# A change to a kernel

A Trainium2 kernel in Tile. Each change is traced through the code before it is run; then its result is given, and at the end why.

## The kernel

This version passes the check below.

~~~python
from contextlib import ExitStack
import concourse.bass as bass
import concourse.tile as tile
from concourse import mybir
from concourse._compat import with_exitstack
from concourse.masks import make_identity, make_upper_triangular
F32 = mybir.dt.float32
I32 = mybir.dt.int32
AF = mybir.ActivationFunctionType
ALU = mybir.AluOpType
AX = mybir.AxisListType
P = 128
EPS = 1e-5
@with_exitstack
def tile_linear_attention_block(
    ctx: ExitStack,
    tc: tile.TileContext,
    x: bass.AP,
    ln_g: bass.AP,
    ln_b: bass.AP,
    w_qkv: bass.AP,
    b_qkv: bass.AP,
    w_gate: bass.AP,
    b_gate: bass.AP,
    w_proj: bass.AP,
    b_proj: bass.AP,
    u1: bass.AP,
    v1: bass.AP,
    b1: bass.AP,
    u2: bass.AP,
    v2: bass.AP,
    b2: bass.AP,
    out: bass.AP,
):
    nc = tc.nc
    B, T, D = x.shape
    DH = 32
    H = D // DH
    NK = D // P
    HG = P // DH
    FF = v1.shape[1]
    NF = FF // P
    R = u1.shape[1]
    NJ = 4
    BT = NJ * P
    NC = B * T // P
    NBLK = NC // NJ
    SEQ = T // P
    assert D == 512 and R == P and T % BT == 0
    xf = x.flatten_outer_dims()
    of = out.flatten_outer_dims()
    const = ctx.enter_context(tc.tile_pool(name="const", bufs=1))
    xp = ctx.enter_context(tc.tile_pool(name="xp", bufs=17))
    work = ctx.enter_context(tc.tile_pool(name="work", bufs=1))
    psum = ctx.enter_context(tc.tile_pool(name="psum", bufs=1, space=bass.MemoryType.PSUM))
    dram = ctx.enter_context(tc.tile_pool(name="dram", bufs=1, space=bass.MemoryType.DRAM))
    def bank(name):
        return psum.tile([P, 512], F32, tag="bank", bufs=6, name=name)
    x_of = {}
    def load_x(c):
        t = xp.tile([P, D], F32, tag="x", name=f"x_{c}")
        nc.sync.dma_start(t, xf[bass.ts(c, P), :])
        x_of[c] = t
    def columns(src, n, name, queue):
        t = const.tile([P, n], F32, tag=name, name=name)
        queue.dma_start(t, src.rearrange("(k p) -> p k", p=P))
        return t
    def weights(src, name, cols=1):
        k, n = src.shape[0] // P, src.shape[1]
        t = const.tile([P, k, n], F32, tag=name, name=name)
        step = max(1, k // 4)
        pieces = []
        for m in range(cols):
            at = slice(m * n // cols, (m + 1) * n // cols)
            for c in range(0, k, step):
                pieces.append(
                    lambda c=c, at=at: nc.sync.dma_start(
                        t[:, c : c + step, at],
                        src[c * P : (c + step) * P, at].rearrange("(k p) n -> p k n", p=P),
                    )
                )
        return t, pieces
    def load(pieces):
        for piece in pieces:
            piece()
    def row(src, tag, bufs, name, queue):
        t = work.tile([1, D], F32, tag=tag, bufs=bufs, name=name)
        queue.dma_start(t, src.unsqueeze(0))
        return t
    load_x(0)
    bg_one = row(b_gate, "a", 4, "bg_one", nc.scalar)
    bp_one = row(b_proj, "oT", 1, "bp_one", nc.scalar)
    b2_one = row(b2, "pT", 1, "b2_one", nc.scalar)
    b_col = columns(ln_b, NK, "b_col", nc.scalar)
    g_col = columns(ln_g, NK, "g_col", nc.scalar)
    wg, pieces = weights(w_gate, "wg")
    load(pieces)
    for c in range(1, NJ):
        load_x(c)
    wqkv, pieces = weights(w_qkv, "wqkv", cols=3)
    load(pieces[:NK])
    bqkv_one = [row(b_qkv[bass.ts(n, D)], "a", 4, f"bqkv_one_{n}", nc.sync) for n in range(3)]
    load(pieces[NK:])
    load_x(NJ)
    wp, pieces = weights(w_proj, "wp")
    load(pieces)
    load_x(NJ + 1)
    b1_col = columns(b1, NF, "b1_col", nc.sync)
    u1_sb, pieces = weights(u1, "u1_sb")
    load(pieces)
    v1_sb, pieces = weights(v1, "v1_sb")
    load(pieces)
    u2_sb, pieces = weights(u2, "u2_sb")
    load(pieces)
    v2_sb, pieces = weights(v2, "v2_sb")
    load(pieces)
    ident = const.tile([P, P], F32, tag="ident", name="ident")
    make_identity(nc, ident)
    causal = const.tile([P, P], F32, tag="causal", name="causal")
    make_upper_triangular(nc, causal, val=1.0, diag=True)
    own_head = const.tile([P, P], F32, tag="own_head", name="own_head")
    nc.gpsimd.memset(own_head, 0.0)
    for r in range(HG):
        nc.gpsimd.memset(own_head[r * DH : (r + 1) * DH, r * DH : (r + 1) * DH], 1.0)
    keep = const.tile([P, NK, P + 1], F32, tag="keep", name="keep")
    nc.gpsimd.memset(keep, 1.0)
    nc.gpsimd.memset(keep[:, :, 0:1], 0.0)
    eps_col = const.tile([P, 1], F32, tag="eps_col", name="eps_col")
    nc.gpsimd.memset(eps_col, EPS)
    first_root = const.tile([P, 1], F32, tag="first_root", name="first_root")
    nc.scalar.activation(first_root, eps_col, AF.Sqrt)
    def new_moments(name):
        return work.tile([P, NJ, nc.vector.BN_AGGR_DIM], F32, tag="mv", bufs=5, name=name)
    def moments(src, mv, j):
        st = work.tile([P, nc.vector.BN_STATS_DIM], F32, tag="st", bufs=3, name="st")
        nc.vector.bn_stats(st, src)
        nc.vector.bn_aggr(mv[:, j, :], st)
    def inverse_deviation(var, tag, name):
        n = var.shape[-1]
        sd = work.tile([P, NJ], F32, tag="sd", bufs=2, name=f"sd_{name}")
        nc.scalar.activation(sd[:, 0:n], var, AF.Sqrt, bias=eps_col)
        rs = work.tile([P, NJ], F32, tag=tag, bufs=5, name=f"{tag}_{name}")
        nc.vector.reciprocal(rs[:, 0:n], sd[:, 0:n])
        return rs[:, 0:n]
    def inverse_deviation_by_steps(var, tag, name):
        n = var.shape[-1]
        v = work.tile([P, NJ], F32, tag="newton_v", name=f"newton_v_{name}")[:, 0:n]
        nc.gpsimd.tensor_scalar_add(v, var, EPS)
        rs = work.tile([P, NJ], F32, tag=tag, bufs=5, name=f"{tag}_{name}")[:, 0:n]
        nc.gpsimd.tensor_scalar(
            rs.bitcast(I32), v.bitcast(I32), -0.5, float(0x5F3759DF), ALU.mult, ALU.add
        )
        t = work.tile([P, NJ], F32, tag="newton_t", name=f"newton_t_{name}")[:, 0:n]
        for _ in range(3):
            nc.gpsimd.tensor_mul(t, rs, rs)
            nc.gpsimd.tensor_mul(t, t, v)
            nc.gpsimd.tensor_scalar(t, t, -0.5, 1.5, ALU.mult, ALU.add)
            nc.gpsimd.tensor_mul(rs, rs, t)
        return rs
    def normalizer(mean, rs, name, engine):
        n = rs.shape[-1]
        shift = work.tile([P, NJ], F32, tag="shift", bufs=6, name=f"shift_{name}")[:, 0:n]
        engine.tensor_mul(shift, mean, rs)
        engine.tensor_scalar_mul(shift, shift, -1.0)
        return rs, shift
    def normalized(src, norm, j, name):
        t = work.tile([P, D], F32, tag="xn", bufs=2, name=name)
        rs, shift = norm
        nc.scalar.activation(
            t, src, AF.Identity, scale=rs[:, j : j + 1], bias=shift[:, j : j + 1]
        )
        return t
    def features_first(src, name):
        ps = bank(name)
        for k in range(NK):
            nc.tensor.transpose(ps[:, bass.ts(k, P)], src[:, bass.ts(k, P)], ident)
        return ps.rearrange("p (g t) -> p g t", t=P)
    NQ = P // DH
    def blocks(src, name):
        st = work.tile([P, NQ, NK, DH], F32, tag="blocks", bufs=3, name=f"blocks_{name}")
        nc.vector.transpose(
            st.rearrange("p j k t -> p k j t"), src.rearrange("p (k j m) -> p k j m", k=NK, m=DH)
        )
        return st
    back = []
    def transfers_back():
        while back:
            back.pop(0)()
    def turned_in_quarters(src, to, name):
        st = blocks(src, name)
        dr = dram.tile([P, NQ, P], F32, tag="dr", bufs=6, name=f"dr_{name}")
        nc.sync.dma_start(dr, st.rearrange("p j k t -> p j (k t)"))
        transfers_back()
        def read():
            for i in range(NQ):
                nc.sync.dma_start(
                    to[:, i].rearrange("p k t -> p (k t)"),
                    dr[i * DH : (i + 1) * DH].rearrange("m j f -> j m f"),
                )
        back.append(read)
    def turned(src, to, name):
        st = blocks(src, name)
        dr = dram.tile([DH, NQ, NK, NQ, DH], F32, tag="drn", bufs=2, name=f"drn_{name}")
        for i in range(NQ):
            nc.sync.dma_start(
                dr[:, :, :, i, :].rearrange("m j k t -> m (j k) t"),
                st[i * DH : (i + 1) * DH].rearrange("m j k t -> m (j k) t"),
            )
        transfers_back()
        back.append(
            lambda: nc.sync.dma_start(
                to.rearrange("p k t -> p (k t)"), dr.rearrange("m j k i t -> j m (k i t)")
            )
        )
    first_norm = {}
    def first_norm_factors(chunks, mv):
        at = slice(chunks[0] % NJ, chunks[-1] % NJ + 1)
        name = str(chunks[0])
        inverse, engine = inverse_deviation_by_steps, nc.gpsimd
        if chunks[0] < NJ:
            inverse, engine = inverse_deviation, nc.vector
        rs = inverse(mv[:, at, 1], "rs_o", name)
        norm = normalizer(mv[:, at, 0], rs, f"o{name}", engine)
        inner = work.tile([P, NJ], F32, tag="inner", bufs=2, name=f"inner_{name}")
        inner = inner[:, 0 : len(chunks)]
        engine.tensor_mul(inner, mv[:, at, 1], rs)
        engine.tensor_mul(inner, inner, rs)
        scale = inverse(inner, "scale", name)
        for n, c in enumerate(chunks):
            first_norm[c] = norm, n, scale[:, n : n + 1]
    xlT_of = {}
    def normalize_chunk(c):
        norm, n, _ = first_norm[c]
        xl = normalized(x_of[c], norm, n, f"xl_{c}")
        t = work.tile([P, NK, P], F32, tag="xlT", bufs=NJ, name=f"xlT_{c}")
        xlT_of[c] = t
        if c < NJ:
            nc.scalar.copy(t, features_first(xl, f"ps_xl_{c}"))
        else:
            turned(xl, t, f"xl_{c}")
    def project(c, w, col, name):
        ps = bank(name)
        for k in range(NK):
            nc.tensor.matmul(
                ps,
                xlT_of[c][:, k, :],
                w[:, k, col : col + D],
                start=(k == 0),
                stop=(k == NK - 1),
            )
        return ps
    def temp(name):
        return work.tile([P, D], F32, tag="tmp", bufs=2, name=name)
    def gate_of(c):
        ps = project(c, wg, 0, f"ps_g_{c}")
        gate = work.tile([P, D], F32, tag="gate", bufs=NJ, name=f"gate_{c}")
        nc.vector.tensor_add(gate, ps, bg_row)
        return gate
    def sigmoid_of(c, gate):
        total = work.tile([P, 1], F32, tag="total", bufs=NJ, name=f"total_{c}")
        nc.scalar.activation(gate, gate, AF.Sigmoid, accum_out=total)
        rg = work.tile([P, 1], F32, tag="rg", bufs=NJ, name=f"rg_{c}")
        return total, rg
    def gate_factor(total, rg):
        nc.vector.tensor_scalar(rg, total, 1.0 / D, EPS, ALU.mult, ALU.add)
        nc.vector.reciprocal(rg, rg)
    def squares_of(c, n, gate, rg):
        ps = project(c, wqkv, n * D, f"ps_qk_{c}_{n}")
        t = temp(f"qk_{c}_{n}")
        nc.vector.scalar_tensor_tensor(
            t, ps, first_norm[c][2], bqkv_row[:, n * D : (n + 1) * D], ALU.mult, ALU.add
        )
        nc.vector.scalar_tensor_tensor(t, t, 0.0, gate, ALU.max, ALU.mult)
        sq = work.tile([P, D], F32, tag="qk"[n], bufs=2, name=f"{'qk'[n]}_{c}")
        nc.scalar.activation(sq, t, AF.Square, scale=rg)
        if n == 0:
            nc.scalar.activation(sq, sq, AF.Identity, bias=eps_col)
        return sq
    def values_of(c):
        scale = first_norm[c][2]
        ps = project(c, wqkv, 2 * D, f"ps_v_{c}")
        v = work.tile([P, D], F32, tag="v", bufs=2, name=f"v_{c}")
        nc.vector.scalar_tensor_tensor(
            v, ps, scale, bqkv_row[:, 2 * D : 3 * D], ALU.mult, ALU.add
        )
        return v
    state = {"S": None, "sums": None, "bank": None}
    def turn_queries(c, q):
        qT = work.tile([P, NQ, NK, DH], F32, tag="qT", bufs=2, name=f"qT_{c}")
        turned_in_quarters(q, qT, f"q_{c}")
        return qT
    def turn_keys(c, k):
        t = work.tile([P, NQ, NK, DH], F32, tag="kq", name=f"kq_{c}")
        turned_in_quarters(k, t, f"k_{c}")
        nc.gpsimd.tensor_scalar_add(k, k, EPS)
        return t
    def sums_of(c, kq, qT):
        kT = work.tile([P, NK, P + 1], F32, tag="kT", bufs=2, name=f"kT_{c}")
        if c % SEQ == 0:
            nc.gpsimd.memset(kT[:, :, 0:1], 0.0)
        else:
            nc.gpsimd.tensor_copy(kT[:, :, 0:1], state["sums"][:, :, P : P + 1])
        nc.scalar.activation(
            kT[:, :, 1 : P + 1].rearrange("p k (i t) -> p k i t", t=DH),
            kq.rearrange("p i k t -> p k i t"),
            AF.Identity,
            bias=eps_col,
        )
        sums = work.tile([P, NK, P + 1], F32, tag="sums", bufs=2, name=f"sums_{c}")
        flat = "p g t -> p (g t)"
        nc.vector.tensor_tensor_scan(
            sums.rearrange(flat),
            keep.rearrange(flat),
            kT.rearrange(flat),
            0.0,
            ALU.mult,
            ALU.add,
        )
        state["sums"] = sums
        qs = work.tile([P, NK, P], F32, tag="qsum", name=f"qsum_{c}")
        nc.gpsimd.tensor_mul(
            qs.rearrange("p k (i t) -> p k i t", t=DH),
            qT.rearrange("p i k t -> p k i t"),
            sums[:, :, 1 : P + 1].rearrange("p k (i t) -> p k i t", t=DH),
        )
        return kT, qs
    def scores_of(c, qT, kT):
        ps = [bank(f"ps_a_{c}_{r}") for r in range(HG)]
        for g in range(NK):
            for r in range(HG):
                rows = slice(r * DH, (r + 1) * DH)
                nc.tensor.matmul(
                    ps[r][:, bass.ts(g, P)],
                    kT[rows, g, 1 : P + 1],
                    qT[rows, :, g, :],
                    start=True,
                    stop=True,
                )
        scores = []
        for r in range(HG):
            a = work.tile([P, NK, P], F32, tag="a", bufs=4, name=f"a_{c}_{r}")
            nc.vector.tensor_tensor(
                a,
                ps[r].rearrange("p (g t) -> p g t", t=P),
                causal.unsqueeze(1).to_broadcast([P, NK, P]),
                ALU.mult,
            )
            scores.append(a)
        return scores
    def inverse_denominators(c, qs):
        back = work.tile([P, H, DH], F32, tag="back", name=f"back_{c}")
        nc.vector.transpose(back.rearrange("p n d -> p (n d)"), qs.rearrange("p g t -> p (g t)"))
        den = work.tile([P, H], F32, tag="den", bufs=2, name=f"den_{c}")
        nc.vector.reduce_sum(den, back, axis=AX.X)
        nc.vector.tensor_scalar_add(den, den, EPS)
        nc.vector.reciprocal(den, den)
        inv = work.tile([P, NK, P], F32, tag="inv", bufs=2, name=f"inv_{c}")
        nc.vector.transpose(
            inv.rearrange("p g t -> p (g t)"), den.unsqueeze(2).to_broadcast([P, H, DH])
        )
        return inv
    def weighted(c, scores, qT, k, v, inv):
        S = state["S"]
        first = c % SEQ == 0
        num = bank(f"ps_n_{c}")
        if not first:
            for g in range(NK):
                nc.tensor.matmul(
                    num[:, bass.ts(g, P)],
                    S[:, g, :],
                    qT[:, :, g, :],
                    start=(g == 0),
                    stop=False,
                    skip_group_check=True,
                )
        for g in range(NK):
            for r in range(HG):
                h = g * HG + r
                nc.tensor.matmul(
                    num[r * DH : (r + 1) * DH, bass.ts(g, P)],
                    v[:, h * DH : (h + 1) * DH],
                    scores[r][:, g, :],
                    start=first and g == 0,
                    stop=True,
                    skip_group_check=True,
                )
        oT = work.tile([P, NK, P], F32, tag="oT", name=f"oT_{c}")
        nc.vector.tensor_tensor(oT, num.rearrange("p (g t) -> p g t", t=P), inv, ALU.mult)
        if c % SEQ != SEQ - 1:
            if first:
                state["bank"] = psum.tile([P, 512], F32, tag="S", name=f"ps_S_{c}")
            for g in range(NK):
                nc.tensor.matmul(
                    state["bank"][:, bass.ts(g, P)],
                    k[:, bass.ts(g, P)],
                    v[:, bass.ts(g, P)],
                    start=first and g == 0,
                    stop=True,
                    skip_group_check=True,
                )
            new = work.tile([P, NK, P], F32, tag="S", bufs=2, name=f"S_{c}")
            nc.vector.tensor_tensor(
                new,
                state["bank"].rearrange("p (g e) -> p g e", e=P),
                own_head.unsqueeze(1).to_broadcast([P, NK, P]),
                ALU.mult,
            )
            state["S"] = new
        return oT
    def project_out(c, oT, mv):
        ps = bank(f"ps_p_{c}")
        for g in range(NK):
            nc.tensor.matmul(ps, oT[:, g, :], wp[:, g, :], start=(g == 0), stop=(g == NK - 1))
        xt = x_of[c]
        nc.vector.tensor_add(xt, ps, xt)
        moments(xt, mv, c % NJ)
    x2T_of = {}
    def second_norm(b, chunks, mv):
        at = slice(chunks[0] % NJ, chunks[-1] % NJ + 1)
        name = str(chunks[0])
        rs = inverse_deviation_by_steps(mv[:, at, 1], "rs_f", name)
        norm = normalizer(mv[:, at, 0], rs, f"f{name}", nc.gpsimd)
        def normalize(n, c):
            if b not in x2T_of:
                x2T_of[b] = work.tile([P, NJ, NQ, NK, DH], F32, tag="x2T", name=f"x2T_{b}")
            xt = x_of[c]
            x2 = normalized(xt, norm, n, f"x2_{c}")
            nc.gpsimd.tensor_add(xt, xt, b2_row)
            to = x2T_of[b][:, c % NJ]
            def turn():
                if c == NC - 1:
                    nc.scalar.copy(
                        to.rearrange("p i k t -> p k i t"),
                        features_first(x2, f"ps_x2_{c}").rearrange("p k (i t) -> p k i t", t=DH),
                    )
                else:
                    turned_in_quarters(x2, to, f"x2_{c}")
            return turn
        return [lambda n=n, c=c: normalize(n, c) for n, c in enumerate(chunks)]
    def feed_forward(b):
        x2T = x2T_of.pop(b)
        held = {"h": {}}
        def down():
            ps = bank(f"ps_P_{b}")
            for k in range(NK):
                nc.tensor.matmul(
                    ps,
                    u1_sb[:, k, :],
                    x2T[:, :, :, k, :].rearrange("p j i t -> p (j i) t"),
                    start=(k == 0),
                    stop=(k == NK - 1),
                )
            held["p"] = work.tile([P, BT], F32, tag="pT", name=f"pT_{b}")
            nc.vector.tensor_copy(held["p"], ps)
            held["q"] = psum.tile([P, BT], F32, tag="acc", name=f"ps_Q_{b}")
        def hidden(f):
            ps = bank(f"ps_h_{b}_{f}")
            nc.tensor.matmul(ps, v1_sb[:, 0, bass.ts(f, P)], held["p"], start=True, stop=True)
            h = work.tile([P, BT], F32, tag="h", bufs=3, name=f"h_{b}_{f}")
            nc.scalar.activation(h, ps, AF.Gelu_apprx_tanh, bias=b1_col[:, f : f + 1])
            held["h"][f] = h
        def gather(f):
            nc.tensor.matmul(
                held["q"], u2_sb[:, f, :], held["h"].pop(f), start=(f == 0), stop=(f == NF - 1)
            )
        def both(f):
            if f < NF:
                hidden(f)
            if f >= 2:
                gather(f - 2)
            if f == NF + 1:
                held["qs"] = work.tile([P, BT], F32, tag="qs", name=f"qs_{b}")
                nc.vector.tensor_copy(held["qs"], held["q"])
        def up(j):
            c = b * NJ + j
            ps = bank(f"ps_u_{c}")
            nc.tensor.matmul(ps, held["qs"][:, bass.ts(j, P)], v2_sb[:, 0, :], start=True, stop=True)
            xt = x_of.pop(c)
            nc.vector.tensor_add(xt, ps, xt)
            nc.sync.dma_start(of[bass.ts(c, P), :], xt)
        return (
            [down]
            + [lambda f=f: both(f) for f in range(NF + 2)]
            + [lambda j=j: up(j) for j in range(NJ)]
        )
    rest = []
    def pump(n):
        for _ in range(min(n, len(rest))):
            rest.pop(0)()
    ones = keep[:, 0, 1 : P + 1]
    bg_row = const.tile([P, D], F32, tag="bg_row", name="bg_row")
    bqkv_row = const.tile([P, 3 * D], F32, tag="bqkv_row", name="bqkv_row")
    bp_row = const.tile([P, D], F32, tag="bp_row", name="bp_row")
    b2_row = const.tile([P, D], F32, tag="b2_row", name="b2_row")
    def spread(to, one, name):
        ps = bank(name)
        nc.tensor.matmul(ps, ones[0:1, :], one, start=True, stop=True)
        nc.scalar.copy(to, ps)
    offsets = {}
    def offset_terms(n):
        cols = slice(n * D, (n + 1) * D)
        t = offsets[n] = temp(f"offset_{n}")
        nc.vector.tensor_scalar_mul(t, wqkv[:, 0, cols], b_col[:, 0:1])
        for k in range(1, NK):
            nc.vector.scalar_tensor_tensor(
                t, wqkv[:, k, cols], b_col[:, k : k + 1], t, ALU.mult, ALU.add
            )
        nc.vector.tensor_add(t[0:1, :], t[0:1, :], bqkv_one[n])
    def gain_in_weights(n, k):
        cols = slice(n * D, (n + 1) * D)
        nc.scalar.activation(wqkv[:, k, cols], wqkv[:, k, cols], AF.Copy, scale=g_col[:, k : k + 1])
    def offset_sum(n):
        cols = slice(n * D, (n + 1) * D)
        ps = bank(f"ps_b_{n}")
        nc.tensor.matmul(ps, ones, offsets.pop(n), start=True, stop=True)
        nc.scalar.copy(bqkv_row[:, cols], ps)
    ctx.enter_context(tc.manual_schedule())
    mv = new_moments("mv_0")
    gates = {}
    moments(x_of[0], mv, 0)
    first_norm_factors([0], mv)
    spread(bg_row, bg_one, "ps_bg")
    normalize_chunk(0)
    for c in range(1, NJ):
        moments(x_of[c], mv, c)
    first_norm_factors(range(1, NJ), mv)
    normalize_chunk(1)
    spread(bp_row, bp_one, "ps_bp")
    spread(b2_row, b2_one, "ps_b2")
    gates[0] = [gate_of(0)]
    normalize_chunk(2)
    offset_terms(0)
    gates[1] = [gate_of(1)]
    normalize_chunk(3)
    for k in range(NK):
        gain_in_weights(0, k)
    gates[2] = [gate_of(2)]
    for c in range(3):
        gates[c] += sigmoid_of(c, gates[c][0])
        gate_factor(*gates[c][1:])
    offset_terms(1)
    gates[3] = [gate_of(3)]
    offset_sum(0)
    offset_terms(2)
    for k in range(NK):
        gain_in_weights(1, k)
    gates[3] += sigmoid_of(3, gates[3][0])
    gate_factor(*gates[3][1:])
    mv_first = mv_second = None
    ready = None
    waiting = []
    def spare():
        return waiting.pop(0)() if waiting else (lambda: None)
    for c in range(NC + 1):
        b, j = divmod(c, NJ)
        e = c - 1
        live = c < NC
        turn = lambda: None
        if live:
            if NJ <= c + 1 < NC:
                normalize_chunk(c + 1)
            if c not in gates:
                gates[c] = [gate_of(c)]
                gates[c] += sigmoid_of(c, gates[c][0])
        if ready is not None:
            q_, k_, v_, qT, kT, qs = ready
            nc.gpsimd.tensor_add(x_of[e], x_of[e], bp_row)
        if live:
            gate, total, rg = gates.pop(c)
            if c >= NJ:
                gate_factor(total, rg)
            turn = spare()
            q = squares_of(c, 0, gate, rg)
            turn()
            q_turned = turn_queries(c, q)
            if c == 0:
                offset_sum(1)
                offset_sum(2)
                for g in range(NK):
                    gain_in_weights(2, g)
            k = squares_of(c, 1, gate, rg)
        if ready is not None:
            scores = scores_of(e, qT, kT)
            inv = inverse_denominators(e, qs)
        if live:
            kq = turn_keys(c, k)
            spare()()
            transfers_back()
            pump(1)
            v = values_of(c)
            if c == 0:
                mv_first = new_moments("mv_1")
                moments(x_of[NJ], mv_first, 0)
            n = c + NJ + 1
            if n < NC:
                if n % NJ == 0:
                    mv_first = new_moments(f"mv_{n // NJ}")
                moments(x_of[n], mv_first, n % NJ)
                if n % NJ == NJ - 1:
                    first_norm_factors(range(n + 1 - NJ, n + 1), mv_first)
            if c + 6 < NC:
                load_x(c + 6)
        else:
            pump(3)
            spare()()
            transfers_back()
        if ready is not None:
            if e % NJ == 0:
                mv_second = new_moments(f"mv2_{e // NJ}")
            oT = weighted(e, scores, qT, k_, v_, inv)
            if not live:
                pump(1)
            project_out(e, oT, mv_second)
            if e // NJ == NBLK - 1:
                waiting += second_norm(NBLK - 1, [e], mv_second)
            elif j == 0:
                waiting += second_norm(b - 1, range(c - NJ, c), mv_second)
            if not live:
                pump(4)
                turn = spare()
                pump(2)
                turn()
        pump(3)
        if live:
            kT, qs = sums_of(c, kq, q_turned)
            ready = q, k, v, q_turned, kT, qs
        if j == 2 and c > NJ:
            rest += feed_forward(b - 1)
            pump(3)
        else:
            pump((1, 2, 3, 1)[j])
    rest += feed_forward(NBLK - 1)
    pump(len(rest))
_INS = [
    "L0_attn_x",
    "L0_attn_ln_g",
    "L0_attn_ln_b",
    "L0_attn_W_qkv",
    "L0_attn_b_qkv",
    "L0_attn_W_gate",
    "L0_attn_b_gate",
    "L0_attn_W_proj",
    "L0_attn_b_proj",
    "L0_ffn_U1",
    "L0_ffn_V1",
    "L0_ffn_b1",
    "L0_ffn_U2",
    "L0_ffn_V2",
    "L0_ffn_b2",
]
_OUTS = [((4, 2048, 512), "float32")]
def kernel(**inputs):
    import numpy as _np
    import concourse.bacc as _bacc
    import concourse.tile as _tile
    from concourse import mybir as _mybir
    from concourse.bass_utils import run_bass_kernel_spmd as _run
    nc = _bacc.Bacc("TRN2", target_bir_lowering=False, num_devices=1)
    arrays, args = {}, []
    for name in _INS:
        a = _np.ascontiguousarray(inputs[name])
        arrays[f"in_{name}_dram"] = a
        args.append(
            nc.dram_tensor(
                f"in_{name}_dram", a.shape, _mybir.dt.from_np(a.dtype), kind="ExternalInput"
            ).ap()
        )
    for i, (shape, dtype) in enumerate(_OUTS):
        dt = _mybir.dt.from_np(_np.dtype(dtype))
        args.append(nc.dram_tensor(f"out_{i}_dram", shape, dt, kind="ExternalOutput").ap())
    with _tile.TileContext(nc) as tc:
        tile_linear_attention_block(tc, *args)
    r = _run(nc, [arrays], core_ids=[0])
    got = tuple(r.results[0][f"out_{i}_dram"] for i in range(len(_OUTS)))
    return got[0]
~~~

## The check

Each version is built for the chip and then run in the instruction-level simulator with its race detector on. The run must end, and the outputs must be finite and agree with the reference within bounds. A version can fail by a data race, a semaphore race, a deadlock, NaN or inf, wrong values, a read of memory that it has not written, or a refusal by the build. The simulator fills memory that was never written with NaN and refuses most reads of bytes that still belong to an earlier tile. Tile gives a tile its slot at its first write; tiles of one tag take their slots in the order in which the code first writes them, while other ready work may be reordered; a deadlock over slots is found when the kernel is built. The race detector takes semaphore waits and drains, with what follows from them, as order. Queue order serves between TensorE's matmuls and transposes, except in the row-tile case below; on another engine it does not order a compute instruction's write after an earlier compute instruction's read, whatever the distance. It also counts as data races, when nothing orders them, two engines on one PSUM bank and 32-partition quadrant, reads included; two matmuls from different row tiles of one tiling mode into one bank and quadrant; and two Pool instructions in which different Q7 cores both read or both write the same 16 partitions, the cores being counted from each operand's start partition. A wait on an engine's compute instruction covers its earlier compute instructions. Most reads of SBUF or PSUM bytes last written under another tensor's name are refused, padding included.

## Change 1, to the kernel above

~~~diff
--- before.py
+++ after.py
@@ -280,10 +280,11 @@
         scale = first_norm[c][2]
         ps = project(c, wqkv, 2 * D, f"ps_v_{c}")
         v = work.tile([P, D], F32, tag="v", bufs=2, name=f"v_{c}")
-        nc.vector.scalar_tensor_tensor(
-            v, ps, scale, bqkv_row[:, 2 * D : 3 * D], ALU.mult, ALU.add
-        )
-        return v
+        def evict():
+            nc.vector.scalar_tensor_tensor(
+                v, ps, scale, bqkv_row[:, 2 * D : 3 * D], ALU.mult, ALU.add
+            )
+        return v, evict
     state = {"S": None, "sums": None, "bank": None}
     def turn_queries(c, q):
         qT = work.tile([P, NQ, NK, DH], F32, tag="qT", bufs=2, name=f"qT_{c}")
@@ -497,9 +498,9 @@
         nc.tensor.matmul(ps, ones[0:1, :], one, start=True, stop=True)
         nc.scalar.copy(to, ps)
     offsets = {}
-    def offset_terms(n):
+    def offset_terms(n, tag, bufs):
         cols = slice(n * D, (n + 1) * D)
-        t = offsets[n] = temp(f"offset_{n}")
+        t = offsets[n] = work.tile([P, D], F32, tag=tag, bufs=bufs, name=f"offset_{n}")
         nc.vector.tensor_scalar_mul(t, wqkv[:, 0, cols], b_col[:, 0:1])
         for k in range(1, NK):
             nc.vector.scalar_tensor_tensor(
@@ -520,84 +521,93 @@
     moments(x_of[0], mv, 0)
     first_norm_factors([0], mv)
     spread(bg_row, bg_one, "ps_bg")
+    spread(bp_row, bp_one, "ps_bp")
     normalize_chunk(0)
     for c in range(1, NJ):
         moments(x_of[c], mv, c)
     first_norm_factors(range(1, NJ), mv)
+    gates[0] = [gate_of(0)]
     normalize_chunk(1)
-    spread(bp_row, bp_one, "ps_bp")
-    spread(b2_row, b2_one, "ps_b2")
-    gates[0] = [gate_of(0)]
+    offset_terms(0, "inv", 2)
+    gates[1] = [gate_of(1)]
     normalize_chunk(2)
-    offset_terms(0)
-    gates[1] = [gate_of(1)]
+    for k in range(NK):
+        gain_in_weights(0, k)
+    for c in range(2):
+        gates[c] += sigmoid_of(c, gates[c][0])
+        gate_factor(*gates[c][1:])
+    offset_terms(1, "inv", 2)
     normalize_chunk(3)
     for k in range(NK):
-        gain_in_weights(0, k)
-    gates[2] = [gate_of(2)]
-    for c in range(3):
-        gates[c] += sigmoid_of(c, gates[c][0])
-        gate_factor(*gates[c][1:])
-    offset_terms(1)
-    gates[3] = [gate_of(3)]
+        gain_in_weights(1, k)
     offset_sum(0)
-    offset_terms(2)
-    for k in range(NK):
-        gain_in_weights(1, k)
-    gates[3] += sigmoid_of(3, gates[3][0])
-    gate_factor(*gates[3][1:])
     mv_first = mv_second = None
     ready = None
     waiting = []
+    EARLY = NJ + 3
     def spare():
         return waiting.pop(0)() if waiting else (lambda: None)
+    def gate_in_step(c):
+        if c < NC and c not in gates:
+            gates[c] = [gate_of(c)]
+            gates[c] += sigmoid_of(c, gates[c][0])
+    def first_moments(n):
+        nonlocal mv_first
+        if n >= NC:
+            return
+        if n % NJ == 0:
+            mv_first = new_moments(f"mv_{n // NJ}")
+        moments(x_of[n], mv_first, n % NJ)
+        if n % NJ == NJ - 1:
+            first_norm_factors(range(n + 1 - NJ, n + 1), mv_first)
     for c in range(NC + 1):
         b, j = divmod(c, NJ)
         e = c - 1
         live = c < NC
-        turn = lambda: None
+        early = c < EARLY
         if live:
             if NJ <= c + 1 < NC:
                 normalize_chunk(c + 1)
-            if c not in gates:
-                gates[c] = [gate_of(c)]
-                gates[c] += sigmoid_of(c, gates[c][0])
+            gate_in_step(c)
         if ready is not None:
             q_, k_, v_, qT, kT, qs = ready
             nc.gpsimd.tensor_add(x_of[e], x_of[e], bp_row)
+            if not early:
+                inv = inverse_denominators(e, qs)
         if live:
             gate, total, rg = gates.pop(c)
-            if c >= NJ:
+            if c > 1:
                 gate_factor(total, rg)
             turn = spare()
             q = squares_of(c, 0, gate, rg)
             turn()
+            if ready is not None and early:
+                inv = inverse_denominators(e, qs)
+            if not early or c == 2:
+                first_moments(c + NJ + 1)
             q_turned = turn_queries(c, q)
             if c == 0:
                 offset_sum(1)
-                offset_sum(2)
+                offset_terms(2, "back", 1)
                 for g in range(NK):
                     gain_in_weights(2, g)
             k = squares_of(c, 1, gate, rg)
+            if c == 0:
+                gate_in_step(2)
         if ready is not None:
             scores = scores_of(e, qT, kT)
-            inv = inverse_denominators(e, qs)
+            if c == 1:
+                gate_in_step(3)
         if live:
             kq = turn_keys(c, k)
-            spare()()
+            if c == NC - 1:
+                spare()()
             transfers_back()
             pump(1)
-            v = values_of(c)
+            v, evict_values = values_of(c)
             if c == 0:
-                mv_first = new_moments("mv_1")
-                moments(x_of[NJ], mv_first, 0)
-            n = c + NJ + 1
-            if n < NC:
-                if n % NJ == 0:
-                    mv_first = new_moments(f"mv_{n // NJ}")
-                moments(x_of[n], mv_first, n % NJ)
-                if n % NJ == NJ - 1:
-                    first_norm_factors(range(n + 1 - NJ, n + 1), mv_first)
+                offset_sum(2)
+                spread(b2_row, b2_one, "ps_b2")
             if c + 6 < NC:
                 load_x(c + 6)
         else:
@@ -605,16 +615,19 @@
             spare()()
             transfers_back()
         if ready is not None:
+            oT = weighted(e, scores, qT, k_, v_, inv)
+        if live:
+            evict_values()
+        if ready is not None:
             if e % NJ == 0:
                 mv_second = new_moments(f"mv2_{e // NJ}")
-            oT = weighted(e, scores, qT, k_, v_, inv)
             if not live:
                 pump(1)
             project_out(e, oT, mv_second)
-            if e // NJ == NBLK - 1:
+            if e >= NC - 2:
                 waiting += second_norm(NBLK - 1, [e], mv_second)
-            elif j == 0:
-                waiting += second_norm(b - 1, range(c - NJ, c), mv_second)
+            elif e % 2 == 1:
+                waiting += second_norm(e // NJ, [e - 1, e], mv_second)
             if not live:
                 pump(4)
                 turn = spare()
@@ -622,6 +635,10 @@
                 turn()
         pump(3)
         if live:
+            if early and c != 2:
+                if c == 0:
+                    first_moments(NJ)
+                first_moments(c + NJ + 1)
             kT, qs = sums_of(c, kq, q_turned)
             ready = q, k, v, q_turned, kT, qs
         if j == 2 and c > NJ:
~~~

### Trace

**Step 1. Hunks in order.**
- `values_of`: matmuls into `ps_v_c` stay; the Vector eviction into `v` becomes the closure `evict`.
- `offset_terms(n, tag, bufs)`: tiles move from tag "tmp" to "inv" (2) or "back" (1).
- Prologue: spreads, gates, gains and offsets are reordered; gates 2 and 3, offset 2 and `b2_row` move into the loop.
- Helpers: `EARLY = 7`, `gate_in_step`, `first_moments`.
- Loop head: `inv` is computed earlier; `gate_factor` runs for c > 1; first moments move.
- Loop middle: `spare()()` only at c = NC-1; `offset_sum(2)` and the b2 spread follow `values_of(0)`.
- Tail: `evict_values()` follows `weighted`; `second_norm` works on pairs; early moments precede `sums_of`.

**Step 2. Is `v` written before it is read, and does its slot free?** `v_c` is first written by `evict_values()`, after `weighted(e)` has read `v_{c-1}`. The tag has 2 slots, so `v_c` needs `v_{c-2}`, last read by `weighted` one step earlier. The new value is first read in the next step, through `ready = q, k, v, ...`. At c=64 `live` is false and no eviction is called. The tile object comes from `work.tile` earlier, but the slot comes at the write.

**Step 3. Does the held `ps_v_c` starve "bank" (6 slots)?** Between `values_of(c)` and its eviction come `ps_n_e` (evicted into `oT` inside `weighted`) and, at c=0, `ps_b_2` and `ps_b2`, each copied out at once. The four score banks are evicted in `scores_of`, before `values_of`. At most two banks are unevicted in code order there. "S" and "acc" take the other two of the eight banks, as before.

**Step 4. Offset tiles in borrowed tags.** "inv" takes `offset_0`, `offset_1`, then `inv_0`, `inv_1`. `offset_sum(0)` is in the prologue and `offset_sum(1)` in c=0; `inv_0` is first written in c=1. "back" takes `offset_2` in c=0, read by `offset_sum(2)` in c=0; `back_0` comes in c=1. Each tile is 2048 bytes per partition, the size of `[P,16,32]` and `[P,4,128]`, so the tags do not grow. `bqkv_one_2` sits in tag "a" and its last reader is `offset_terms(2)` in c=0; `scores_of` first writes `a_0_r` in c=1. `b2_one` in "pT" is read in c=0; `pT_0` arrives with the first `down`.

**Step 5. Are weights scaled before the bias sum reads them?** `offset_terms(0)` precedes gain 0, `offset_terms(1)` precedes gain 1, and at c=0 `offset_terms(2, "back", 1)` precedes gain 2. Gains 0, 1 and 2 each precede their `project`. `bqkv_row` third 0 is written in the prologue, third 1 before `squares_of(0, 1, ...)`, and third 2 after the matmuls of `values_of(0)` but before `evict_values()`. That last one would be a fault with the old immediate eviction; the deferral closes it. `b2_row` is first read by a spare at c=3.

**Step 6. Gates.** The prologue gives gates 0 and 1 all three entries and their factor. `gate_in_step(2)` runs in c=0 and `gate_in_step(3)` in c=1; their factors come at c=2 and 3 through `if c > 1`. Gate 4 is made in c=4 and needs the slot of gate 0, last read in c=0. `xlT_2` and `xlT_3` still hold their slots: `xlT_4` is first written at c=3 and takes that of `xlT_0`, last read by `values_of(0)`.

**Step 7. Is every chunk counted once in `first_moments`?** c=0 tail: n=4 and 5. c=1 tail: 6. c=2 middle: 7, which calls `first_norm_factors(4..7)`, before `normalize_chunk(4)` at c=3. c=3 to 6 tails: 8 to 11, factors before `normalize_chunk(8)` at c=7. c=7 middle: 12, and so on; c=10 gives 15, before chunk 12 at c=11. Chunk n=c+5 was loaded by `load_x` in step c-1 (x_4 and x_5 in the prologue). `nonlocal mv_first` has an enclosing binding.

**Step 8. Are the second norms all issued before `feed_forward` takes `x2T`?** For block k, e=4k+1 (c=4k+2) queues two chunks and e=4k+3 (c=4k+4) two more. One spare per step gives chunk 4k at c=4k+3, 4k+1 at 4k+4, 4k+2 at 4k+5, 4k+3 at 4k+6. The last turn's read is flushed by `transfers_back()` inside `turn_queries` in that same step. `feed_forward(k)` is queued at the end of c=4k+6, so all four reads stand before `down`.

**Step 9. `x2T` has one slot: is the old block's reader issued before the new block's first write?** This is tighter than before. `x2T_b` is now first written at c=4b+3; the last reader of `x2T_{b-1}` is `down`, queued at the end of c=4b+2 behind anything left in `rest`. If `rest` held three or more items, `down` would come after the waiting DMA and a cycle would threaten. NF is not printed as a number. With FF = 2048, NF = 16 and the list has 1+18+4 = 23 items. Pumps: 3 at the end of c=6, 5 at c=7, 5 at c=8, 6 at c=9, and 1+3 at c=10, a sum of 23. `rest` is empty when block 1 is appended, and `pump(3)` issues `down` at once. The write at c=11 follows it. The pump constants match 23 exactly, which supports NF = 16.

**Step 10. The end (NC=64).** c=62 issues chunk 59 and queues 60 and 61. c=63 issues 60 and, through `if c == NC - 1`, 61; then e=62 is queued by `e >= NC - 2`. c=64 issues 62, then 63 after `project_out`, by the TensorE transposes. `down` of block 14 was issued at c=62, before `x2T_15` is written at c=63. Block 15 is popped after the loop, complete.

**Step 11. Small tiles.** "shift" has 6 slots; each block but the first and the last, which allocate four, now allocates three, and an `o` shift lives from c=4k-2 to c=4k+2, less than the eight steps that six allocations span. `rs_f` has 5 slots at two per block (three in the last), each used within two steps. `mv2_k` columns 0:2 are read before columns 2:4 are written, in one tile whose dependences Tile tracks. `xn` has 2 slots, and every turn reads its tile in the same step. `kq_c` is written after `sums_of(c-1)` read its predecessor.

**Step 12. `inv` moved before the squares.** `qs` of e was written at the end of the previous step. `inv_e` needs the slot of `inv_{e-2}`, read by the `weighted` of the previous step. At c=64 `early` is false, so the first branch defines it; c=1 to 6 take the second. "qsum" is rewritten only at the tail. Engines and operand memories are unchanged; the moved Pool operations all start at partition 0, so Q7 cores do not cross.

**Step 13. Weighing.** No failing access was found. The riskiest is the first write of `x2T_b` at c=4b+3 into a single slot; `rest += feed_forward(b - 1)` followed by `pump(3)` on an empty list closes it, given NF = 16. The forecast is a pass, with a slot deadlock as the remaining danger.

Verdict before the run: it passes the check (chance of passing: 88 in 100).

### Result

The version passed the check. It also gave the right result on a Trainium2 chip.

## Why change 1 passed

A near version read memory that it had not written, or went out of bounds:

~~~text
RuntimeError: Attempt to read data for sbuf tensor mv_1_373 (id: 85) accessed memory that's partially uninitialized
~~~

From that version to this one:

~~~diff
--- before.py
+++ after.py
@@ -589,7 +589,7 @@
             if c == 0:
                 offset_sum(1)
+                offset_terms(2, "back", 1)
                 for g in range(NK):
                     gain_in_weights(2, g)
-                offset_terms(2, "back", 1)
             k = squares_of(c, 1, gate, rg)
             if c == 0:
@@ -639,6 +639,5 @@
                 if c == 0:
                     first_moments(NJ)
-                else:
-                    first_moments(c + NJ + 1)
+                first_moments(c + NJ + 1)
             kT, qs = sums_of(c, kq, q_turned)
             ready = q, k, v, q_turned, kT, qs
~~~

The easiest thing to break is the split of the first moments. At c=2, `first_moments(c + NJ + 1)` gives n=7 and calls `first_norm_factors` on chunks 4 to 7, which reads all four entries of `mv_1`. Their writers are n=4 and n=5 in the tail of c=0, n=6 in the tail of c=1, and n=7 itself. What keeps this right is the unconditional `first_moments(c + NJ + 1)` after `if c == 0: first_moments(NJ)`.

The near version put it under `else:`, so c=0 gave only n=4. Chunk 5's entry was never written, and the c=2 read found it, most likely through `mv[:, at, 1]`; the message names `mv_1_373` and "partially uninitialized". The deciding rule, most reads of unwritten memory are refused, comes from the check and that message.

The near version also ran `offset_terms(2, "back", 1)` after `gain_in_weights(2, g)`, so the bias sum would have taken weights already multiplied by the gain. This version restores the order. What that fault alone does is not run.

The deferred `evict_values()` keeps `v_0` behind `offset_sum(2)`, which writes its third of `bqkv_row`. `x2T` stays safe because `rest` is empty when the next `down` is queued.

The trace in hindsight. The forecast was right. Step 7 decides it: "c=0 tail: n=4 and 5" counts the very entry whose loss broke the near version. Step 5 closes the offset order and the late third of `bqkv_row`.

Step 12 is false in "read by the `weighted` of the previous step". With e=c-1, `inv_{e-2}` is read by `weighted(e-2)` in step c-2, two steps back; the previous step reads `inv_{e-1}`. The slot is free all the same.

Step 9 rests on a guess, "With FF = 2048, NF = 16". Its pump sum recounts to 3+5+5+6+4 = 23, equal to 1+18+4. The pass settles the doubt about a slot deadlock on `x2T`. Step 13 ranked that access above the `mv_1` entries, the place the near run shows to be fragile.

To carry over. When per-chunk statistics that fill one shared tile are moved to different places for early and late trips, list which trip writes each entry before the grouped read, the first trip's extra call included. When weights are scaled in place, check that every sum over the unscaled weights is issued first.
